# A change to a kernel

A Trainium2 kernel in raw Bass. Each change is traced through the code before it is run; then its result is given, and at the end why.

## The inputs

From the reference program:

~~~python
kernel_name = 'mk_sandwich_d1_jaxref_r4_6e304d'
~~~

The reference program's inputs, by name, type and shape:

~~~text
L0_attn_x: float32 [8, 1024, 256]
L0_attn_norm_w: float32 [256]
L0_attn_in_proj_w: float32 [256, 1024]
L0_attn_conv_w: float32 [512, 1, 4]
L0_attn_conv_b: float32 [512]
L0_attn_A_log: float32 [512, 16]
L0_attn_D: float32 [512]
L0_attn_x_proj_w: float32 [512, 33]
L0_attn_dt_proj_w: float32 [1, 512]
L0_attn_dt_proj_b: float32 [512]
L0_attn_out_proj_w: float32 [512, 256]
L0_ffn_gate_weight: float32 [16, 256]
L0_ffn_e_bias: float32 [16]
L0_ffn_gate_proj: float32 [16, 128, 256]
L0_ffn_up_proj: float32 [16, 128, 256]
L0_ffn_down_proj: float32 [16, 256, 128]
~~~

## The kernel

This version passes the check below. Parts that the changes do not touch are left out, as marked.

~~~python
from contextlib import ExitStack
import numpy as np
import concourse.bass as bass
from concourse import mybir
F32 = mybir.dt.float32
I32 = mybir.dt.int32
ALU = mybir.AluOpType
ACT = mybir.ActivationFunctionType
AX = mybir.AxisListType
P = 128
BATCH, SEQ, DM = (8, 1024, 256)
DI, NS, TAPS = (512, 16, 4)
NE, NG, DE, TOPK, TOPG = (16, 4, 128, 4, 2)
CH = 512
TB = CH // P
KM = DM // P
MT = DI // P
HALVES = SEQ // CH
NC = BATCH * HALVES
SG = 4
CB = P // SG
NSIG = NS // SG
NBETA = P // CB
GPC = MT * NSIG
NGRP = NC * GPC
HIST = TAPS - 1
NH, NTH, NWD = (3, 4, 4)
DVE_CONV = (0, 1)
PE_CONV = (2, 3)
MOFF = 10
LATE2 = GPC - MOFF
LN_EPS, RMS_EPS = (1e-05, 1e-06)
RSQRT_MAGIC = float(1597463007)
RSQRT_K = 0.375 ** 0.5
assert NSIG == 4 and NBETA == 4 and MT == 4 and NE == GPC and KM == 2 and TB == 4
FILLS = ['b2', 'k2', 'r0', 'r1', 'b3', 'k3', 'z0', 'xp', 'x0', 'x1', 'rt', 'db', 'ct', 'z1', 'z2', 'z3', 'xT0', 'xT1', 'b0', 'b1']
E_FILLS = ('xT0', 'xT1', 'b0', 'b1')
FIRST_FILLS = ['b2', 'b3', 'k2', 'k3', 'z0', 'xp', 'db', 'z1', 'z2', 'z3', 'xT0', 'xT1', 'b0', 'b1']
P_FILLS = ('r0', 'r1', 'x0', 'x1', 'rt', 'ct')
FREED_BY = dict(xT0='xT0', xT1='xT1', b0='tap0', b1='tap1', b2='raw2', b3='raw3', k2='tap2', k3='tap3', z0='z0', z1='z1', z2='z2', z3='z3', xp='xd', db='dt', r0='rev0', r1='rev1', x0='x2T0', x1='x2T1', rt='ex', ct='cmT')
def in_e(p):
    return 0 <= p + 2 < NC
def in_f(p):
    return 0 <= p + 1 < NC
def in_p(p):
    return 0 <= p - 1 < NC
def fills_of(p):
    if p == -1:
        return FIRST_FILLS
    return [f for f in FILLS if (in_e(p) if f in E_FILLS else in_p(p) if f in P_FILLS else in_f(p))]
FILL_NO = {pf: k for k, pf in enumerate([(p, f) for p in range(-2, NC + 1) for f in fills_of(p)])}
FILL_AT = {k: pf for pf, k in FILL_NO.items()}
NFP = 5
def bank_no(p, f):
    return FILL_NO[p, f] % NFP if p < 0 else 0
def rsqrt_names(tag):
    return [f'{tag}_{s}' for s in ('guess', 'a0', 't0', 'q0', 'y0', 'a1', 't1', 'y1')]
class Steps:
    def __init__(self, sem, names, first=None):
        self.sem, self.names, self.per, self.first = (sem, names, len(names), first or names)
        assert len(set(names)) == len(names) and set(names) == set(self.first)
    def at(self, c, name):
        return c * self.per + (self.names if c else self.first).index(name) + 1
def sandwich_kernel(nc, x, w_in, w_out, w_gu, w_dn, w_x, w_rt, cols, alog, ebias, consts, sel_dt, out):
    with ExitStack() as ctx:
        def sb(name, shape, dt=F32):
            return ctx.enter_context(nc.sbuf_tensor(name, shape, dt))
        def pb(name):
            return ctx.enter_context(nc.psum_tensor(name, [P, 512], F32))
        def sem(name):
            return ctx.enter_context(nc.semaphore(name))
        def scratch(name, shape):
            return nc.dram_tensor(name, shape, F32, kind='Internal').ap()
# ... lines 74 to 77 left out
        def tokens(t, c):
            return t.rearrange('(c b p) h -> c p b h', b=TB, p=P)[c]
        def channels(t, c):
            return t.rearrange('(c m p) t -> c p m t', m=MT, p=P)[c]
# ... lines 82 to 88 left out
        A = sb('A', [P, GPC * NBETA])
# ... lines 90 to 103 left out
        DX = sb('DX', [P, MT, CH])
# ... lines 105 to 107 left out
        R = flat[:, 0:8 * TB * NE].rearrange('p (k e) -> p k e', k=8)
        my = sb('my', [P, TB, DM])[:, :, :]
        xd_cm = sb('xd_cm', [64 + NE, CH])
        xd, cmT = (xd_cm[0:2 * NS + 1, :], xd_cm[64:64 + NE, :])
        XB = sb('XB', [P, MT, HIST + CH])
        dt = XB[:, :, HIST:HIST + CH]
        XC = sb('XC', [P, 2, MT, CH])
        SZ = sb('SZ', [P, 2, MT, CH])
        e_s = sb('e_s', [P, TB])
        n_sq = sb('n_sq', [P, 3 * TB])
        n_v = sb('n_v', [P, 4 * TB])
        n_a = sb('n_a', [P, 4 * TB])
        n_nm = sb('n_nm', [P, 4, 4 * TB])
        n_rs = sb('n_rs', [P, 4, 4 * TB])
        n_nb = sb('n_nb', [P, 4, 4 * TB])
        dtr = sb('dtr', [P, 2, NBETA, CH])
        dxr = sb('dxr', [P, 2, NBETA, CH])
        Bb = sb('Bb', [P, NSIG, CH])
        Cb = sb('Cb', [P, NSIG, CH])
        hs = sb('hs', [P, NH, NBETA, CH])
        carry = sb('carry', [P, GPC * NBETA])
        x1 = sb('x1', [P, 2, TB, DM])
        x2T = sb('x2T', [P, 2, KM, CH])
        p_s = sb('p_s', [P, TB])
        b_s = sb('b_s', [P, TB])
        p_w = sb('p_w', [P, 3, TB])
        p_nb = sb('p_nb', [P, TB])
        top8 = sb('top8', [P, TB, 8])
        comb = sb('comb', [P, TB * NE])
        picked = sb('picked', [P, TB, NE + 1])
        th = sb('th', [P, NTH, CH])
        cmb = sb('cmb', [P, 2, CH])
        z_s = sb('z_s', [P, 3, TB])
        z_w = sb('z_w', [P, 3, TB])
        z_nb = sb('z_nb', [P, TB])
        dA = [pb('dA0'), pb('dA1')]
        Y, Gp, Up, FP = (pb('Y'), pb('Gp'), pb('Up'), pb('FP'))
        MY = [pb('MY0'), pb('MY1')]
        banks = [FP, Gp, Up, MY[0], MY[1]]
        n_dve = Steps(sem('n_dve'), rsqrt_names('r') + ['nb'])
        e_act = Steps(sem('e_act'), ['sum', 'nm', 'sq', 'var', 'xr'])
        f_act = Steps(sem('f_act'), ['xT0', 'xT1', 'raw0', 'tap0', 'raw1', 'tap1', 'raw2', 'tap2', 'raw3', 'tap3', 'z0', 'silu_x', 'xd', 'dt', 'z1', 'z2', 'z3'],
            ['xT0', 'xT1', 'raw0', 'tap0', 'raw1', 'tap1', 'raw2', 'raw3', 'tap2', 'tap3', 'silu_x', 'z0', 'xd', 'dt', 'z1', 'z2', 'z3'])
        s_gate = sem('s_gate')
        f_dve = Steps(sem('f_dve'), [f'c{k}{m}' for m in DVE_CONV for k in range(HIST)] + ['hist', 'dx'])
        fp_full = sem('fp_full')
        s_u, s_dA, s_h, s_keep, s_c, s_y, y_gate = (sem(k) for k in ('s_u', 's_dA', 's_h', 's_keep', 's_c', 's_y', 'y_gate'))
        route = ['score', 'sfc', 'ps', 'hs', 'gs', 'geq', 'ggt', 'gq', 'gr', 'tmp', 'top', 'le', 'eq', 'nle', 'cs', 'ok', 'oke', 'sel', 'w', 'ws', 'wr']
        p_dve = Steps(sem('p_dve'), rsqrt_names('q') + ['Bnb'] + route)
        p_act = Steps(sem('p_act'), ['xn0', 'xn1', 'rev0', 'nm0', 'rev1', 'nm1', 'sq', 'var', 'ro', 'sq2', 'var2', 'x2', 'x2T0', 'x2T1', 'ex', 'sig', 'comb', 'cmT'])
        m_g, m_u, m_d, m_th, m_v, m_w, m_a = (sem(k) for k in ('m_g', 'm_u', 'm_d', 'm_th', 'm_v', 'm_w', 'm_a'))
        z_act = Steps(sem('z_act'), ['my', 'nm', 'sq', 'var', 'zn'])
        z_dve = Steps(sem('z_dve'), rsqrt_names('r') + ['nb'])
        ld_w, ld_w2, w_act, w_dve = (sem(k) for k in ('ld_w', 'ld_w2', 'w_act', 'w_dve'))
        ld_xin = sem('ld_xin')
        ld_x = [sem(f'ld_x{k}') for k in range(2)]
        ld_dt = [sem(f'ld_dt{k}') for k in range(2)]
        ld_dx = [sem(f'ld_dx{k}') for k in range(4)]
        ld_B = [sem(f'ld_B{s}') for s in range(NSIG)]
        ld_C = [sem(f'ld_C{s}') for s in range(NSIG)]
        ld_cm = [sem(f'ld_cm{k}') for k in range(2)]
        ld_wd = [sem(f'ld_wd{k}') for k in range(NWD)]
        st_dt, st_dx, st_xd, st_cm = (sem(k) for k in ('st_dt', 'st_dx', 'st_xd', 'st_cm'))
        st_out = [sem(f'st_out{k}') for k in range(2)]
        dt_0, dx_0, st_dt0, st_dx0 = (sem(k) for k in ('dt_0', 'dx_0', 'st_dt0', 'st_dx0'))
        x1_sum, out_sum, z_add = (sem(k) for k in ('x1_sum', 'out_sum', 'z_add'))
        block = ctx.enter_context(nc.Block())
        early = [(Cst, consts), (Cols, cols), (Win, w_in), (A, alog), (Wx, w_x), (SelDt, sel_dt)]
        late = [(Wout, w_out), (Wrt, w_rt), (Ebias, ebias), (Wgu, w_gu)]
        def bank(p, f):
            return banks[bank_no(p, f)]
        def filled(p, f):
            return FILL_NO[p, f] + 1
        slots = {GPC + MOFF + q: [q] for q in range(NC * NE)}
        last = GPC * (NC - 1) + MOFF
        for G in range(last, last + NE):
            slots[G] = []
        for e in range(NE):
            slots[last + (e // 2 if e < 2 * LATE2 else e - LATE2 + 4)].append((NC - 2) * NE + e)
        def experts_at(G):
            return slots.get(G, [])
        def groups():
            for p in range(-2, NC + 2):
                for g in range(GPC):
                    yield (p, g, p * GPC + g)
        @block.sync
        def _(sp):
            def load_weights(lot, done):
                for t, src in lot:
                    sp.dma_start(t[tuple((slice(None) for _ in src.shape))], src).then_inc(done, 16)
            def load_xin(c):
                if c > 0:
                    sp.wait_ge(fp_full, filled(c - 3, 'xT1'))
                sp.dma_start(xin[:, :, :], tokens(x, c)).then_inc(ld_xin, 16)
            def load_dt(M):
                if M == 0:
                    sp.wait_ge(st_dt0, 16)
                elif M == 1:
                    sp.wait_ge(st_dt, 16)
                elif M % MT == 0:
                    sp.wait_ge(st_dt, 16 * (M // MT + 1))
                if M >= 2:
                    sp.wait_ge(s_dA, (M - 1) * NSIG * NBETA)
                src = dt_d.rearrange('(M c b) t -> M c (b t)', b=NBETA, c=CB)[M]
                sp.dma_start(dtr[:, M % 2, :, :].rearrange('p b t -> p (b t)'), src.unsqueeze(1).broadcast_to([CB, SG, NBETA * CH])).then_inc(ld_dt[M % 2], 16)
# ... lines 213 to 223 left out
            def load_B(c, s):
                if s == 0:
                    sp.wait_ge(st_xd, 16 * (c + 1))
                if c > 0:
                    sp.wait_ge(s_u, c * GPC - NSIG + s + 1)
                src = bc_d.rearrange('(c k s g) t -> c k s g t', c=NC, k=2, s=NSIG)[c, 0, s]
                sp.dma_start(Bb[:, s, :], src.unsqueeze(0).broadcast_to([CB, SG, CH])).then_inc(ld_B[s], 16)
            def load_C(c, s):
                if c > 0:
                    sp.wait_ge(s_c, c * GPC - NSIG + s + 1)
                src = bc_d.rearrange('(c k s g) t -> c k s g t', c=NC, k=2, s=NSIG)[c, 1, s]
                sp.dma_start(Cb[:, s, :], src.unsqueeze(0).broadcast_to([CB, SG, CH])).then_inc(ld_C[s], 16)
            def load_cm(q):
                if q % NE == 0:
                    sp.wait_ge(st_cm, 16 * (q // NE + 1))
                if q >= 2:
                    sp.wait_ge(m_a, q - 1)
                sp.dma_start(cmb[:, q % 2, :], cm_d[q].partition_broadcast(P)).then_inc(ld_cm[q % 2], 16)
            def load_wd(q):
                if q >= NWD:
                    sp.wait_ge(m_d, q - NWD + 1)
                sp.dma_start(Wdn[:, q % NWD, :], w_dn[:, q % NE, :]).then_inc(ld_wd[q % NWD], 16)
# ... lines 246 to 265 left out
                load_C(0, 1)
                load_B(0, 3)
            load_xin(0)
            load_weights(early, ld_w)
            for p, g, G in groups():
                c = p + 1
                for q in experts_at(G - 1):
                    load_cm(q)
                for q in experts_at(G):
                    load_wd(q)
                if p == -1 and g == 8:
                    first_part()
                if in_f(p) and p >= 0:
                    if g == 8:
                        sp.wait_ge(f_act.sem, f_act.at(c, 'xd'))
                        sp.dma_start(bc_d.rearrange('(c r) t -> c r t', c=NC)[c], xd[0:2 * NS, :]).then_inc(st_xd, 16)
                    if g == 10:
                        sp.wait_ge(f_act.sem, f_act.at(c, 'dt'))
                        sp.dma_start(channels(dt_d, c), dt).then_inc(st_dt, 16)
                    if g == 11:
                        sp.wait_ge(f_dve.sem, f_dve.at(c, 'dx'))
                        sp.dma_start(channels(dx_d, c), DX[:, :, :]).then_inc(st_dx, 16)
                if in_p(p) and g == 10:
                    sp.wait_ge(p_act.sem, p_act.at(p - 1, 'cmT'))
                    sp.dma_start(cm_d.rearrange('(c e) t -> c e t', c=NC)[p - 1], cmT[:, :]).then_inc(st_cm, 16)
                if 0 <= p < NC:
                    M = p * MT
                    if g in (4, 8):
                        load_dt(M + g // NSIG + 1)
                        load_dx(M + g // NSIG + 1, 0)
                        load_dx(M + g // NSIG + 1, 1)
                    if g in (0, 1):
                        load_C(p, g + 2)
                if in_f(p) and p >= 0 and g >= 12:
                    load_B(c, g - 12)
                if in_p(p) and p < NC and g == 7:
                    sp.wait_ge(x1_sum, p)
                    sp.dma_start(tokens(out, p - 1), x1[:, (p - 1) % 2, :, :]).then_inc(st_out[(p - 1) % 2], 16)
                if g == 14 and p - 2 == NC - 1:
                    sp.wait_ge(z_add, 1)
                    sp.dma_start(tokens(out, NC - 1), my).then_inc(st_out[(NC - 1) % 2], 16)
                if g == 1 and 0 < p + 2 < NC:
                    load_xin(p + 2)
                if in_f(p) and p >= 0 and g == 13:
                    load_dt(c * MT)
                    load_dx(c * MT, 0)
                    load_dx(c * MT, 1)
                if in_f(p) and p >= 0 and g == 14:
                    load_C(c, 0)
                if g == 15:
                    if 0 <= p < NC:
                        if p >= 2:
                            sp.wait_ge(st_out[p % 2], 16 * (p // 2))
                            sp.wait_ge(p_act.sem, p_act.at(p - 2, 'x2'))
                        sp.dma_start(x1[:, p % 2, :, :], tokens(x, p)).then_inc(ld_x[p % 2], 16)
                    if in_f(p) and p >= 0:
                        load_C(c, 1)
                if 0 <= p < NC and g == 0:
                    load_dt(p * MT + 1)
                    load_dx(p * MT + 1, 0)
                    load_dx(p * MT + 1, 1)
                if p == 0 and g == 2:
                    load_weights(late, ld_w2)
            for k in range(2):
                sp.wait_ge(st_out[k], 16 * (NC // 2))
            sp.wait_ge(out_sum, 16 * (NC - 1))
        @block.tensor
        def _(pe):
            pe.wait_ge(ld_w, 16 * len(early))
            def bank_free(p, f):
                k = max((n for n in range(FILL_NO[p, f]) if bank_no(*FILL_AT[n]) == bank_no(p, f)), default=None)
                if k is not None:
                    p0, f0 = FILL_AT[k]
                    if f0 in P_FILLS:
                        pe.wait_ge(p_act.sem, p_act.at(p0 - 1, FREED_BY[f0]))
                    else:
                        pe.wait_ge(f_act.sem, f_act.at(p0 + (2 if f0 in E_FILLS else 1), FREED_BY[f0]))
            def e_turn(p, q):
                c = p + 2
                bank_free(p, f'xT{q}')
                if q == 0:
                    pe.wait_ge(e_act.sem, e_act.at(c, 'xr'))
                for b in range(TB):
                    mm = pe.transpose(bank(p, f'xT{q}')[:, b * P:(b + 1) * P], xin[:, b, q * P:(q + 1) * P], ident)
                mm.then_inc(fp_full, 1)
            def f_in(p, f):
                c = p + (2 if f in E_FILLS else 1)
                bank_free(p, f)
                if f == 'b0':
                    pe.wait_ge(f_act.sem, f_act.at(c, 'xT1'))
                    if c == 0:
                        pe.wait_ge(w_dve, 1)
                c0 = (int(f[1]) + (MT if f[0] == 'z' else 0)) * P
                for q in range(KM):
                    mm = pe.matmul(bank(p, f)[:, :], Win[:, q, c0:c0 + P], xT[:, q, :], start=q == 0, stop=q == KM - 1)
                mm.then_inc(fp_full, 1)
            def f_conv(p, m):
                c = p + 1
                bank_free(p, f'k{m}')
                pe.wait_ge(f_act.sem, f_act.at(c, f'raw{m}'))
                if m == PE_CONV[0] and c > 0:
                    pe.wait_ge(f_dve.sem, f_dve.at(c - 1, 'hist'))
                if m == PE_CONV[0] and c == 0:
                    pe.wait_ge(w_dve, 2)
                for k in range(TAPS):
                    mm = pe.matmul(bank(p, f'k{m}')[:, :], Kdiag[:, PE_CONV.index(m) * TAPS + k, :], XB[:, m, k:k + CH], start=k == 0, stop=k == TAPS - 1)
                mm.then_inc(fp_full, 1)
            def f_x(p):
                c = p + 1
                bank_free(p, 'xp')
                pe.wait_ge(f_act.sem, f_act.at(c, 'silu_x'))
                for m in range(MT):
                    mm = pe.matmul(bank(p, 'xp')[0:2 * NS + 1, :], Wx[:, m, :], XC[:, c % 2, m, :], start=m == 0, stop=m == MT - 1)
                mm.then_inc(fp_full, 1)
            def f_dt(p):
                c = p + 1
                bank_free(p, 'db')
                pe.wait_ge(f_act.sem, f_act.at(c, 'xd'))
                pe.matmul(bank(p, 'db')[:, :], SelDt[:, :], xd[:, :], start=True, stop=True).then_inc(fp_full, 1)
            def p_out(p, k):
                c = p - 1
                bank_free(p, f'r{k}')
                if k == 0:
                    pe.wait_ge(p_act.sem, p_act.at(c, 'xn1'))
                    pe.wait_ge(y_gate, (c + 1) * MT)
                for b in (2 * k, 2 * k + 1):
                    o = FP[:, (b % 2) * DM:(b % 2 + 1) * DM]
                    for m in range(MT):
                        pe.matmul(o, SZ[:, c % 2, m, b * P:(b + 1) * P], Wout[:, m, :], start=m == 0, stop=False)
                    mm = pe.matmul(o, ident, rn[:, b, :], start=False, stop=True)
                mm.then_inc(fp_full, 1)
            def p_turn(p, q):
                c = p - 1
                bank_free(p, f'x{q}')
                if q == 0:
                    pe.wait_ge(p_act.sem, p_act.at(c, 'x2'))
                for b in range(TB):
                    mm = pe.transpose(FP[:, b * P:(b + 1) * P], rn[:, b, q * P:(q + 1) * P], ident)
                mm.then_inc(fp_full, 1)
            def p_route(p):
                c = p - 1
                bank_free(p, 'rt')
                pe.wait_ge(p_act.sem, p_act.at(c, 'x2T1'))
                for b in range(TB):
                    for q in range(KM):
                        mm = pe.matmul(FP[:, b * NE:(b + 1) * NE], x2T[:, c % 2, q, b * P:(b + 1) * P], Wrt[:, q, :], start=q == 0, stop=q == KM - 1)
                mm.then_inc(fp_full, 1)
            def p_comb(p):
                c = p - 1
                bank_free(p, 'ct')
                pe.wait_ge(p_act.sem, p_act.at(c, 'comb'))
                for b in range(TB):
                    mm = pe.transpose(FP[0:NE, b * P:(b + 1) * P], comb[:, b * NE:(b + 1) * NE], ident)
                mm.then_inc(fp_full, 1)
            def gate(q):
                c, e = divmod(q, NE)
                if e == 0:
                    pe.wait_ge(p_act.sem, p_act.at(c, 'x2T1'))
                if q >= 1:
                    pe.wait_ge(m_v, q)
                for k in range(KM):
                    mm = pe.matmul(Gp[:, :], Wgu[:, k, e, 0:DE], x2T[:, c % 2, k, :], start=k == 0, stop=k == KM - 1)
                mm.then_inc(m_g, 1)
            def up(q):
                c, e = divmod(q, NE)
                if q >= 1:
                    pe.wait_ge(m_w, q)
                for k in range(KM):
                    mm = pe.matmul(Up[:, :], Wgu[:, k, e, DE:2 * DE], x2T[:, c % 2, k, :], start=k == 0, stop=k == KM - 1)
                mm.then_inc(m_u, 1)
            def down(q):
                c, e = divmod(q, NE)
                pe.wait_ge(m_a, q + 1)
                pe.wait_ge(ld_wd[q % NWD], 16 * (q // NWD + 1))
                if e == 0 and c > 0:
                    pe.wait_ge(z_act.sem, z_act.at(c - 1, 'my'))
                for b in range(TB):
                    mm = pe.matmul(MY[b // 2][:, (b % 2) * DM:(b % 2 + 1) * DM], th[:, q % NTH, b * P:(b + 1) * P], Wdn[:, q % NWD, :], start=e == 0 and b % 2 == 0, stop=e == NE - 1 and b % 2 == 1)
                mm.then_inc(m_d, 1)
# ... lines 445 to 453 left out
                pe.wait_ge(s_c, G + 1)
                for beta in range(NBETA):
                    mm = pe.matmul(Y[beta * CB:(beta + 1) * CB, :], sel_y, hs[:, G % NH, beta, :], start=False, stop=s == NSIG - 1, tile_position=(0, beta * CB))
                mm.then_inc(s_y, 1)
            def first_part():
                e_turn(-2, 0)
                e_turn(-2, 1)
                f_in(-2, 'b0')
                f_in(-2, 'b1')
                f_in(-1, 'b2')
                f_in(-1, 'b3')
                f_conv(-1, 2)
                f_conv(-1, 3)
                f_in(-1, 'z0')
                f_x(-1)
                f_dt(-1)
                for m in range(1, MT):
                    f_in(-1, f'z{m}')
                e_turn(-1, 0)
                e_turn(-1, 1)
                f_in(-1, 'b0')
                f_in(-1, 'b1')
            first_part()
            for p, g, G in groups():
                if p < 0:
                    continue
                F, R_ = (in_f(p), in_p(p))
                now = experts_at(G)
                if p == 1 and g == 2:
                    pe.wait_ge(ld_w2, 16 * len(late))
                if 0 <= G - 2 < NGRP:
                    add_states(G - 2)
                if now:
                    gate(now[0])
                    up(now[0])
                if F and g in (0, 4, 5, 11):
                    f_in(p, {0: 'b2', 4: 'b3', 5: 'z0', 11: 'z2'}[g])
                if F and g == 9:
                    f_dt(p)
                if F and g == 7:
                    f_x(p)
                if R_ and g in (2, 3):
                    p_out(p, g - 2)
                if R_ and g == 8:
                    p_turn(p, 1)
                if R_ and g == 10:
                    p_comb(p)
                if in_e(p) and g == 13:
                    e_turn(p, 1)
                if in_e(p) and g in (14, 15):
                    f_in(p, f'b{g - 14}')
                for q in experts_at(G - 2):
                    down(q)
                if R_ and g == 7:
                    p_turn(p, 0)
                if R_ and g == 8:
                    p_route(p)
                if F and g in (0, 4):
                    f_conv(p, PE_CONV[g // 4])
                if F and g in (10, 11):
                    f_in(p, {10: 'z1', 11: 'z3'}[g])
                if in_e(p) and g == 12:
                    e_turn(p, 0)
                if len(now) == 2:
                    gate(now[1])
                    up(now[1])
        @block.scalar
        def _(act):
            def decay(h):
                G, beta = divmod(h, NBETA)
                M = G // NSIG
                if h % (NSIG * NBETA) == 0:
                    act.wait_ge(ld_dt[M % 2], 16 * (M // 2 + 1))
                if h >= 2:
                    act.wait_ge(s_h, h - 1)
                k = h % (GPC * NBETA)
                act.activation(dA[h % 2][:, :], dtr[:, M % 2, beta, :], ACT.Exp, scale=A[:, k:k + 1]).then_inc(s_dA, 1)
            def tanh(q):
                act.wait_ge(m_g, q + 1)
                if q >= NTH:
                    act.wait_ge(m_d, q - NTH + 1)
                act.activation(th[:, q % NTH, :], Gp[:, :], ACT.Tanh, scale=0.5).then_inc(m_th, 1)
            def squares(x, sq, nm, waste):
                for b in range(TB):
                    ins = act.activation(waste[b], x[:, b, :], ACT.Square, bias=nm[:, b:b + 1], accum_out=sq[:, b:b + 1])
                return ins
            def variance(v, sq):
                return act.activation(v, sq, ACT.Copy, scale=1.0 / DM, bias=LN_EPS)
            dx_half = [flat[:, (TB + b) * DM:(TB + b + 1) * DM] for b in range(TB)]
            xb_half = [XB[:, b // 2, HIST + b % 2 * DM:HIST + (b % 2 + 1) * DM] for b in range(TB)]
            def e_sums(c):
                act.wait_ge(ld_xin, 16 * (c + 1))
                for b in range(TB):
                    ins = act.activation(xin[:, b, :], xin[:, b, :], ACT.Copy, accum_out=e_s[:, b:b + 1])
                ins.then_inc(e_act.sem, 1)
            def e_squares(c):
                if c >= 2:
                    act.wait_ge(st_dx, 16 * min(c - 1, NC))
                act.wait_ge(e_act.sem, e_act.at(c, 'sum'))
                act.activation(n_nm[:, c % 4, 0:2 * TB].rearrange('p (k b) -> p k b', k=2), e_s[:, :].unsqueeze(1).broadcast_to([P, 2, TB]), ACT.Copy, scale=-1.0 / DM).then_inc(e_act.sem, 1)
                act.wait_ge(e_act.sem, e_act.at(c, 'nm'))
                squares(xin, n_sq[:, 0:TB], n_nm[:, c % 4, TB:2 * TB], dx_half).then_inc(e_act.sem, 1)
                act.wait_ge(e_act.sem, e_act.at(c, 'sq'))
                act.activation(n_v[:, 0:TB], n_sq[:, 0:TB], ACT.Copy, scale=(1.0 + RMS_EPS) / DM, bias=LN_EPS * RMS_EPS)
                variance(n_v[:, TB:2 * TB], n_sq[:, 0:TB]).then_inc(e_act.sem, 1)
            def e_norm(c):
                act.wait_ge(n_dve.sem, n_dve.at(c, 'nb'))
                for b in range(TB):
                    ins = act.activation(xin[:, b, :], xin[:, b, :], ACT.Identity, scale=n_rs[:, c % 4, b:b + 1], bias=n_nb[:, c % 4, b:b + 1])
                ins.then_inc(e_act.sem, 1)
            def e_xT(p, q):
                act.wait_ge(fp_full, filled(p, f'xT{q}'))
                act.activation(xT[:, q, :], bank(p, f'xT{q}')[:, :], ACT.Copy).then_inc(f_act.sem, 1)
            def f_b(p, m):
                c = p + (2 if m in DVE_CONV else 1)
                act.wait_ge(fp_full, filled(p, f'b{m}'))
                if m == 0 and c > 0:
                    act.wait_ge(f_dve.sem, f_dve.at(c - 1, 'dx'))
                    act.wait_ge(st_dt, 16 * c)
                act.activation(XB[:, m, HIST:], bank(p, f'b{m}')[:, :], ACT.Copy).then_inc(f_act.sem, 1)
                if m in DVE_CONV:
                    if c >= 2:
                        act.wait_ge(s_y, (c - 2) * GPC + m * NSIG + 1)
                    act.activation(XC[:, c % 2, m, :], bank(p, f'b{m}')[:, :], ACT.Identity, scale=conv_w[:, m, HIST:HIST + 1], bias=conv_b[:, m:m + 1]).then_inc(f_act.sem, 1)
            def f_tap(p, m):
                c = p + 1
                act.wait_ge(fp_full, filled(p, f'k{m}'))
                if c >= 2:
                    act.wait_ge(s_y, (c - 2) * GPC + m * NSIG + 1)
                act.activation(XC[:, c % 2, m, :], bank(p, f'k{m}')[:, :], ACT.Identity, bias=conv_b[:, m:m + 1]).then_inc(f_act.sem, 1)
            def f_z(p, m):
                c = p + 1
                act.wait_ge(fp_full, filled(p, f'z{m}'))
                act.activation(SZ[:, c % 2, m, :], bank(p, f'z{m}')[:, :], ACT.Copy).then_inc(f_act.sem, 1)
            def f_silu(p):
                c = p + 1
                act.wait_ge(f_dve.sem, f_dve.at(c, f'c{HIST - 1}{DVE_CONV[-1]}'))
                act.wait_ge(f_act.sem, f_act.at(c, f'tap{PE_CONV[-1]}'))
                act.activation(XC[:, c % 2, :, :], XC[:, c % 2, :, :], ACT.Silu).then_inc(f_act.sem, 1)
            def f_silu_z(p):
                c = p + 1
                act.wait_ge(f_act.sem, f_act.at(c, 'z3'))
                act.activation(SZ[:, c % 2, :, :], SZ[:, c % 2, :, :], ACT.Silu).then_inc(s_gate, 1)
            def f_xd(p):
                c = p + 1
                act.wait_ge(fp_full, filled(p, 'xp'))
                if c > 0:
                    act.wait_ge(st_xd, 16 * c)
                act.activation(xd[:, :], bank(p, 'xp')[0:2 * NS + 1, :], ACT.Copy).then_inc(f_act.sem, 1)
            def f_softplus(p):
                c = p + 1
                act.wait_ge(fp_full, filled(p, 'db'))
                act.wait_ge(f_dve.sem, f_dve.at(c, 'hist'))
                for m in range(MT):
                    ins = act.activation(dt[:, m, :], bank(p, 'db')[:, :], ACT.Softplus, scale=dt_w[:, m:m + 1], bias=dt_b[:, m:m + 1])
                    if c == 0 and m == 0:
                        ins.then_inc(dt_0, 1)
                ins.then_inc(f_act.sem, 1)
            def keep_ends(G):
                k = G % GPC * NBETA
                act.wait_ge(s_h, (G + 1) * NBETA)
                act.activation(carry[:, k:k + NBETA], hs[:, G % NH, :, CH - 1], ACT.Copy).then_inc(s_keep, 1)
            def p_xn(p, k):
                c = p - 1
                if k == 0:
                    act.wait_ge(ld_x[c % 2], 16 * (c // 2 + 1))
                    act.wait_ge(n_dve.sem, n_dve.at(c, 'nb'))
                    act.wait_ge(st_dx, 16 * min(p + 1, NC))
                for b in (2 * k, 2 * k + 1):
                    ins = act.activation(rn[:, b, :], x1[:, c % 2, b, :], ACT.Identity, scale=n_rs[:, c % 4, TB + b:TB + b + 1], bias=n_nb[:, c % 4, TB + b:TB + b + 1])
                ins.then_inc(p_act.sem, 1)
            def p_rev(p, k):
                act.wait_ge(fp_full, filled(p, f'r{k}'))
                for b in (2 * k, 2 * k + 1):
                    ins = act.activation(rn[:, b, :], FP[:, b % 2 * DM:(b % 2 + 1) * DM], ACT.Copy, accum_out=p_s[:, b:b + 1])
                ins.then_inc(p_act.sem, 1)
            def p_squares(p, k):
                c = p - 1
                act.wait_ge(p_act.sem, p_act.at(c, f'rev{k}'))
                nm = n_nm[:, (p + 2) % 4, 2 * TB:3 * TB]
                act.activation(nm[:, 2 * k:2 * k + 2], p_s[:, 2 * k:2 * k + 2], ACT.Copy, scale=-1.0 / DM).then_inc(p_act.sem, 1)
                act.wait_ge(e_act.sem, e_act.at(min(p + 2, NC - 1), 'sq'))
                act.wait_ge(p_act.sem, p_act.at(c, f'nm{k}'))
                for b in (2 * k, 2 * k + 1):
                    ins = act.activation(dx_half[b], rn[:, b, :], ACT.Square, bias=nm[:, b:b + 1], accum_out=n_sq[:, TB + b:TB + b + 1])
                if k == 1:
                    ins.then_inc(p_act.sem, 1)
                    act.wait_ge(p_act.sem, p_act.at(c, 'sq'))
                    variance(n_v[:, 2 * TB:3 * TB], n_sq[:, TB:2 * TB]).then_inc(p_act.sem, 1)
            def p_squares2(p):
                act.wait_ge(x1_sum, p)
                squares(x1[:, (p - 1) % 2, :, :], b_s, n_nm[:, (p - 1) % 4, TB:2 * TB], dx_half).then_inc(p_act.sem, 1)
                act.wait_ge(p_act.sem, p_act.at(p - 1, 'sq2'))
                variance(p_w[:, 0, :], b_s[:, :]).then_inc(p_act.sem, 1)
            def p_ro(p):
                c = p - 1
                act.wait_ge(n_dve.sem, n_dve.at(p + 2, 'nb'))
                for b in range(TB):
                    ins = act.activation(rn[:, b, :], rn[:, b, :], ACT.Identity, scale=n_rs[:, (p + 2) % 4, 2 * TB + b:2 * TB + b + 1], bias=n_nb[:, (p + 2) % 4, 2 * TB + b:2 * TB + b + 1])
                ins.then_inc(p_act.sem, 1)
            def p_x2(p):
                c = p - 1
                act.wait_ge(p_dve.sem, p_dve.at(c, 'Bnb'))
                for b in range(TB):
                    ins = act.activation(rn[:, b, :], x1[:, c % 2, b, :], ACT.Identity, scale=p_w[:, 1, b:b + 1], bias=p_nb[:, b:b + 1])
                ins.then_inc(p_act.sem, 1)
            def p_x2T(p, k):
                c = p - 1
                act.wait_ge(fp_full, filled(p, f'x{k}'))
                if k == 0 and c >= 2:
                    act.wait_ge(m_u, (c - 1) * NE)
                act.activation(x2T[:, c % 2, k, :], FP[:, :], ACT.Copy).then_inc(p_act.sem, 1)
            def p_sig(p):
                c = p - 1
                act.wait_ge(fp_full, filled(p, 'rt'))
                act.activation(R[:, 0, :], FP[:, 0:TB * NE], ACT.Exp, scale=-1.0).then_inc(p_act.sem, 1)
                act.wait_ge(p_act.sem, p_act.at(c, 'ex'))
                act.activation(R[:, 0, :], R[:, 0, :], ACT.Copy, bias=1.0).then_inc(p_act.sem, 1)
            def p_comb(p):
                c = p - 1
                act.wait_ge(p_dve.sem, p_dve.at(c, 'wr'))
                if c > 0:
                    act.wait_ge(fp_full, filled(p - 1, 'ct'))
                for b in range(TB):
                    ins = act.activation(comb[:, b * NE:(b + 1) * NE], picked[:, b, 0:NE], ACT.Copy, scale=R[:, 7, 2 * TB + b:2 * TB + b + 1])
                ins.then_inc(p_act.sem, 1)
            def p_cmT(p):
                act.wait_ge(fp_full, filled(p, 'ct'))
                if p >= 2:
                    act.wait_ge(st_cm, 16 * (p - 1))
                act.activation(cmT[:, :], FP[0:NE, :], ACT.Copy, scale=0.5).then_inc(p_act.sem, 1)
            def z_my(c):
                p = c + 2
                act.wait_ge(m_d, (c + 1) * NE)
                if c > 0:
                    act.wait_ge(out_sum, 16 * c)
                for b in range(TB):
                    ins = act.activation(my[:, b, :], MY[b // 2][:, b % 2 * DM:(b % 2 + 1) * DM], ACT.Copy, accum_out=z_s[:, 0, b:b + 1])
                ins.then_inc(z_act.sem, 1)
            def z_squares(c):
                if c < NC - 2:
                    act.wait_ge(st_dx, 16 * min(c + 4, NC))
                    nm, sq, waste, v = (n_nm[:, (c + 5) % 4, 3 * TB:], n_sq[:, 2 * TB:], dx_half, n_v[:, 3 * TB:])
                else:
                    act.wait_ge(st_dt, 16 * NC)
                    act.wait_ge(f_dve.sem, f_dve.at(NC - 1, 'dx'))
                    nm, sq, waste, v = (z_s[:, 2, :], z_s[:, 1, :], xb_half, z_w[:, 0, :])
                act.wait_ge(z_act.sem, z_act.at(c, 'my'))
                act.activation(nm, z_s[:, 0, :], ACT.Copy, scale=-1.0 / DM).then_inc(z_act.sem, 1)
                act.wait_ge(z_act.sem, z_act.at(c, 'nm'))
                squares(my, sq, nm, waste).then_inc(z_act.sem, 1)
                act.wait_ge(z_act.sem, z_act.at(c, 'sq'))
                variance(v, sq).then_inc(z_act.sem, 1)
            def z_norm(c):
                if c < NC - 2:
                    act.wait_ge(n_dve.sem, n_dve.at(c + 5, 'nb'))
                    rs, nb = (t[:, (c + 5) % 4, 3 * TB:] for t in (n_rs, n_nb))
                else:
                    act.wait_ge(z_dve.sem, z_dve.at(c - (NC - 2), 'nb'))
                    rs, nb = (z_w[:, 1, :], z_nb)
                for b in range(TB):
                    ins = act.activation(my[:, b, :], my[:, b, :], ACT.Identity, scale=rs[:, b:b + 1], bias=nb[:, b:b + 1])
                ins.then_inc(z_act.sem, 1)
            def first_part():
                e_sums(0)
                e_squares(0)
                act.wait_ge(ld_w, 16 * len(early))
                act.activation(A[:, :], A[:, :], ACT.Exp).then_inc(w_act, 1)
                e_norm(0)
                e_xT(-2, 0)
                e_xT(-2, 1)
                f_b(-2, 0)
                f_b(-2, 1)
                f_b(-1, 2)
                f_b(-1, 3)
                e_sums(1)
                e_squares(1)
                act.activation(comb[:, 0:1], Cols[:, 0:1], ACT.Silu)
                f_tap(-1, 2)
                f_tap(-1, 3)
                f_silu(-1)
                e_norm(1)
                f_z(-1, 0)
                act.activation(comb[:, 1:2], Cols[:, 0:1], ACT.Softplus)
                f_xd(-1)
                f_softplus(-1)
                for m in range(1, MT):
                    f_z(-1, m)
                f_silu_z(-1)
                act.wait_ge(w_dve, 3)
                decay(0)
                decay(1)
                e_xT(-1, 0)
                e_xT(-1, 1)
            first_part()
            for p, g, G in groups():
                if p < 0:
                    continue
                F, R_ = (in_f(p), in_p(p))
                if 0 <= p < NC:
                    decay(G * NBETA + 2)
                    decay(G * NBETA + 3)
                if len(experts_at(G - 1)) == 2:
                    tanh(experts_at(G - 1)[1])
                if R_ and g in (3, 4):
                    p_rev(p, g - 3)
                if R_ and g == 4:
                    p_squares(p, 1)
                if R_ and g == 8:
                    p_x2T(p, 0)
                if R_ and g == 9:
                    p_sig(p)
                if F and g == 5:
                    f_tap(p, PE_CONV[1])
                if F and g in (11, 12):
                    f_z(p, {11: 1, 12: 3}[g])
                if R_ and g == 7:
                    p_x2(p)
                if in_e(p) and g == 13:
                    e_xT(p, 1)
                if 0 <= p + 2 < NC and g == 3:
                    e_squares(p + 2)
                if g == 15 and 0 <= p - 2 < NC - 2:
                    z_squares(p - 2)
                if g == 5 and 0 <= p - 3 < NC - 2:
                    z_norm(p - 3)
                if g == 12 and NC - 2 <= p - 2 < NC:
                    z_squares(p - 2)
                if 0 <= G + 1 < NGRP:
                    decay((G + 1) * NBETA)
                    decay((G + 1) * NBETA + 1)
                if experts_at(G):
                    tanh(experts_at(G)[0])
                if 0 <= p < NC and p % HALVES < HALVES - 1:
                    keep_ends(G)
                if p == 0 and g == 0:
                    f_b(-1, 0)
                    f_b(-1, 1)
                if F and g in (0, 4):
                    f_b(p, 2 + g // 4)
                if F and g == 1:
                    f_tap(p, PE_CONV[0])
                if R_ and g in (0, 1):
                    p_xn(p, g)
                if 0 <= p + 2 < NC and g == 2:
                    e_sums(p + 2)
                if R_ and g == 3:
                    p_squares(p, 0)
                if R_ and g == 5:
                    p_squares2(p)
                if R_ and g == 4:
                    p_ro(p)
                if F and g == 5:
                    f_z(p, 0)
                if F and g == 6:
                    f_silu(p)
                if F and g == 7:
                    f_xd(p)
                if R_ and g == 8:
                    p_x2T(p, 1)
                if in_e(p) and g == 8:
                    e_norm(p + 2)
                if F and g == 9:
                    f_softplus(p)
                if R_ and g == 9:
                    p_comb(p)
                if R_ and g == 10:
                    p_cmT(p)
                if F and g == 11:
                    f_z(p, 2)
                if g == 11 and 0 <= p - 2 < NC:
                    z_my(p - 2)
                if g == 12 and NC - 2 <= p - 2 < NC:
                    z_norm(p - 2)
                if in_e(p) and g == 12:
                    e_xT(p, 0)
                if F and g == 13:
                    f_silu_z(p)
                if in_e(p) and g in (14, 15):
                    f_b(p, g - 14)
        @block.gpsimd
        def _(pool):
            def weigh(q):
                pool.wait_ge(m_w, q + 1)
                pool.wait_ge(ld_cm[q % 2], 16 * (q // 2 + 1))
                pool.tensor_tensor(th[:, q % NTH, :], th[:, q % NTH, :], cmb[:, q % 2, :], ALU.mult).then_inc(m_a, 1)
            def add_out(c):
                pool.wait_ge(z_act.sem, z_act.at(c, 'zn'))
                pool.wait_ge(st_out[c % 2], 16 * (c // 2 + 1))
                pool.dma_start(tokens(out, c), my, accum_op=ALU.add).then_inc(out_sum, 16)
            def read_out(G):
                c, m, s = (G // GPC, G // NSIG % MT, G % NSIG)
                if m == 0:
                    pool.wait_ge(ld_C[s], 16 * (c + 1))
                if c % HALVES < HALVES - 1:
                    pool.wait_ge(s_keep, c // HALVES * GPC + G % GPC + 1)
                else:
                    pool.wait_ge(s_h, (G + 1) * NBETA)
                pool.tensor_tensor(hs[:, G % NH, :, :], hs[:, G % NH, :, :], Cb[:, s, :].unsqueeze(1).broadcast_to([P, NBETA, CH]), ALU.mult).then_inc(s_c, 1)
            for p, g, G in groups():
                if g == 10 and 0 <= p - 3 < NC - 2:
                    add_out(p - 3)
                if g == 13 and p - 2 == NC - 2:
                    add_out(p - 2)
                if 0 <= G < NGRP:
                    pool.wait_ge(s_u, G + 1)
                for q in experts_at(G - 2):
                    weigh(q)
                if 0 <= G - 1 < NGRP:
                    read_out(G - 1)
        @block.vector
        def _(dve):
            def prepare():
                dve.wait_ge(ld_w, 16 * len(early))
                for q in range(KM):
                    ins = dve.tensor_scalar(Win[:, q, :], Win[:, q, :], norm_w[:, q:q + 1], None, ALU.mult)
                ins.then_inc(w_dve, 1)
                for m in range(MT):
                    dve.tensor_scalar(Ddiag[:, m, :], to_y, d_col[:, m:m + 1], None, ALU.mult)
# ... lines 873 to 881 left out
                def done(name):
                    dve.wait_ge(steps.sem, steps.at(c, f'{tag}_{name}'))
# ... lines 884 to 899 left out
            def norms(p):
                i = p + 2
                E, R_, Z = (i < NC, in_p(p), 0 <= p - 3 < NC - 2)
                c0, c1 = (0 if E else 2 * TB, (4 if Z else 3 if R_ else 2) * TB)
                if E:
                    dve.wait_ge(e_act.sem, e_act.at(i, 'var'))
                if Z:
                    dve.wait_ge(z_act.sem, z_act.at(p - 3, 'var'))
                if R_:
                    dve.wait_ge(p_act.sem, p_act.at(p - 1, 'var'))
                newton(n_dve, i, 'r', n_v[:, c0:c1], n_rs[:, i % 4, c0:c1], n_a[:, c0:c1])
                dve.tensor_tensor(n_nb[:, i % 4, c0:c1], n_nm[:, i % 4, c0:c1], n_rs[:, i % 4, c0:c1], ALU.mult).then_inc(n_dve.sem, 1)
# ... lines 912 to 921 left out
            def keep_history(p):
                c = p + 1
                dve.wait_ge(f_dve.sem, f_dve.at(c, f'c{HIST - 1}{DVE_CONV[-1]}'))
                dve.wait_ge(fp_full, filled(p, f'k{PE_CONV[-1]}'))
                if c % HALVES < HALVES - 1:
                    dve.tensor_scalar(XB[:, :, 0:HIST], XB[:, :, CH:CH + HIST], 1.0, None, ALU.mult).then_inc(f_dve.sem, 1)
                else:
                    dve.memset(XB[:, :, 0:HIST], 0.0).then_inc(f_dve.sem, 1)
            def f_dx(p):
# ... lines 931 to 935 left out
                if in_p(p):
                    dve.wait_ge(p_act.sem, p_act.at(p - 1, 'comb'))
                if c == 0:
                    dve.tensor_tensor(DX[:, 1:, :], dt[:, 1:, :], XC[:, 0, 1:, :], ALU.mult).then_inc(f_dve.sem, 1)
# ... lines 940 to 964 left out
            def y_out(G):
                c, m = (G // GPC, G // NSIG % MT)
                dve.wait_ge(s_y, G + 1)
                if m == 0:
                    dve.wait_ge(s_gate, c + 1)
                dve.tensor_tensor(SZ[:, c % 2, m, :], Y[:, :], SZ[:, c % 2, m, :], ALU.mult).then_inc(y_gate, 1)
            def p_scale2(p):
                c = p - 1
                dve.wait_ge(p_act.sem, p_act.at(c, 'var2'))
                newton(p_dve, c, 'q', p_w[:, 0, :], p_w[:, 1, :], p_w[:, 2, :])
                dve.tensor_tensor(p_nb[:, :], n_nm[:, c % 4, TB:2 * TB], p_w[:, 1, :], ALU.mult).then_inc(p_dve.sem, 1)
            NGB = TB * NG
# ... lines 977 to 993 left out
            def route_groups(p):
                c = p - 1
                def done(name):
                    dve.wait_ge(p_dve.sem, p_dve.at(c, name))
                dve.wait_ge(p_act.sem, p_act.at(c, 'sig'))
                dve.reciprocal(score, den).then_inc(p_dve.sem, 1)
                done('score')
# ... lines 1001 to 1019 left out
                def done(name):
                    dve.wait_ge(p_dve.sem, p_dve.at(c, name))
# ... lines 1022 to 1043 left out
            def expert_gate(q):
                dve.wait_ge(m_th, q + 1)
                dve.scalar_tensor_tensor(out=th[:, q % NTH, :], in0=th[:, q % NTH, :], scalar=1.0, in1=Gp[:, :], op0=ALU.add, op1=ALU.mult).then_inc(m_v, 1)
            def expert_up(q):
                dve.wait_ge(m_u, q + 1)
                dve.wait_ge(m_v, q + 1)
                dve.tensor_tensor(th[:, q % NTH, :], Up[:, :], th[:, q % NTH, :], ALU.mult).then_inc(m_w, 1)
            def z_scale(c):
                k = c - (NC - 2)
                dve.wait_ge(z_act.sem, z_act.at(c, 'var'))
                newton(z_dve, k, 'r', z_w[:, 0, :], z_w[:, 1, :], z_w[:, 2, :])
                dve.tensor_tensor(z_nb[:, :], z_s[:, 2, :], z_w[:, 1, :], ALU.mult).then_inc(z_dve.sem, 1)
            def add_x1(c):
                dve.wait_ge(p_act.sem, p_act.at(c, 'ro'))
                dve.wait_ge(ld_x[c % 2], 16 * (c // 2 + 1))
                dve.tensor_tensor(x1[:, c % 2, :, :], rn, x1[:, c % 2, :, :], ALU.add).then_inc(x1_sum, 1)
            def last_out():
                dve.wait_ge(z_act.sem, z_act.at(NC - 1, 'zn'))
                dve.tensor_tensor(my, my, x1[:, (NC - 1) % 2, :, :], ALU.add).then_inc(z_add, 1)
            for p, g, G in groups():
                F, R_ = (in_f(p), in_p(p))
                S = 0 <= p < NC
# ... lines 1066 to 1083 left out
                if F and g in (2, 3):
                    conv(p, g - 2)
                if g == 4 and (R_ or 0 <= p + 2 < NC):
                    norms(p)
                    if p == -2:
                        prepare()
                if R_ and g == 5:
                    add_x1(p - 1)
                if R_ and g == 6:
                    p_scale2(p)
                if R_ and g == 9:
                    route_groups(p)
                    route_experts(p)
# ... lines 1097 to 1108 left out
def kernel(**inputs):
# ... lines 1110 to 1126 left out
    not_first = np.tile((np.arange(NE) > 0).astype(np.float32), TB).reshape(1, -1)
    sel_dt = np.zeros((2 * NS + 1, P), np.float32)
    sel_dt[2 * NS] = 1.0
    arrays = dict(x=np.ascontiguousarray(g['attn_x'].reshape(BATCH * SEQ, DM)), w_in=tiles(w_in), w_out=tiles(w_out), w_gu=tiles(np.concatenate([gate, up], axis=2)), w_dn=np.ascontiguousarray(g['ffn_down_proj'].transpose(2, 0, 1)), w_x=tiles(g['attn_x_proj_w'][:, order]), w_rt=tiles(np.ascontiguousarray(g['ffn_gate_weight'].T)), cols=np.concatenate([conv, col(g['attn_conv_b']), col(g['attn_dt_proj_w']), col(g['attn_dt_proj_b']), col(g['attn_D']), tiles(g['attn_norm_w'].reshape(DM, 1))[:, :, 0]], axis=1), alog=alog, ebias=np.broadcast_to(np.tile(g['ffn_e_bias'], TB), (P, TB * NE)), consts=np.concatenate([eye, np.repeat(np.eye(CB, dtype=np.float32), SG, axis=0), np.broadcast_to(before_g, (P, NG * NG)), np.broadcast_to(not_first, (P, TB * NE)), eye[:, y_order]], axis=1), sel_dt=sel_dt)
    nc = bacc.Bacc('TRN2', target_bir_lowering=False, num_devices=1, dynamic_dma_scratch_size=2048)
    feed, args = ({}, [])
    for name, a in arrays.items():
        a = np.ascontiguousarray(a)
        feed[f'in_{name}'] = a
        args.append(nc.dram_tensor(f'in_{name}', a.shape, mybir.dt.from_np(a.dtype), kind='ExternalInput').ap())
    o = nc.dram_tensor('out_0', (BATCH * SEQ, DM), F32, kind='ExternalOutput').ap()
# ... lines 1138 to 1141 left out
~~~

## The check

Each version is built for the chip and then run in the instruction-level simulator with its race detector on. The run must end, and the outputs must be finite and agree with the reference within bounds. A version can fail by a data race, a semaphore race, a deadlock, NaN or inf, wrong values, a read of memory that it has not written, or a refusal by the build. The simulator fills memory that was never written with NaN and refuses most reads of bytes that still belong to an earlier tile.

## Change 1, to the kernel above

~~~diff
--- before.py
+++ after.py
@@ -154,7 +154,7 @@
         s_u, s_dA, s_h, s_keep, s_c, s_y, y_gate = (sem(k) for k in ('s_u', 's_dA', 's_h', 's_keep', 's_c', 's_y', 'y_gate'))
         route = ['score', 'sfc', 'ps', 'hs', 'gs', 'geq', 'ggt', 'gq', 'gr', 'tmp', 'top', 'le', 'eq', 'nle', 'cs', 'ok', 'oke', 'sel', 'w', 'ws', 'wr']
         p_dve = Steps(sem('p_dve'), rsqrt_names('q') + ['Bnb'] + route)
-        p_act = Steps(sem('p_act'), ['xn0', 'xn1', 'rev0', 'nm0', 'rev1', 'nm1', 'sq', 'var', 'ro', 'sq2', 'var2', 'x2', 'x2T0', 'x2T1', 'ex', 'sig', 'comb', 'cmT'])
+        p_act = Steps(sem('p_act'), ['xn0', 'xn1', 'rev0', 'rev1', 'nm0', 'nm1', 'sq', 'var', 'ro', 'sq2', 'var2', 'x2', 'x2T0', 'x2T1', 'ex', 'sig', 'comb', 'cmT'])
         m_g, m_u, m_d, m_th, m_v, m_w, m_a = (sem(k) for k in ('m_g', 'm_u', 'm_d', 'm_th', 'm_v', 'm_w', 'm_a'))
         z_act = Steps(sem('z_act'), ['my', 'nm', 'sq', 'var', 'zn'])
         z_dve = Steps(sem('z_dve'), rsqrt_names('r') + ['nb'])
@@ -304,7 +304,7 @@
                 if g == 14 and p - 2 == NC - 1:
                     sp.wait_ge(z_add, 1)
                     sp.dma_start(tokens(out, NC - 1), my).then_inc(st_out[(NC - 1) % 2], 16)
-                if g == 1 and 0 < p + 2 < NC:
+                if g == 0 and 0 < p + 2 < NC:
                     load_xin(p + 2)
                 if in_f(p) and p >= 0 and g == 13:
                     load_dt(c * MT)
@@ -492,18 +492,20 @@
                     f_dt(p)
                 if F and g == 7:
                     f_x(p)
-                if R_ and g in (2, 3):
-                    p_out(p, g - 2)
+                if R_ and g == 2:
+                    p_out(p, 0)
                 if R_ and g == 8:
                     p_turn(p, 1)
                 if R_ and g == 10:
                     p_comb(p)
                 if in_e(p) and g == 13:
-                    e_turn(p, 1)
+                    e_turn(p, 0)
                 if in_e(p) and g in (14, 15):
                     f_in(p, f'b{g - 14}')
                 for q in experts_at(G - 2):
                     down(q)
+                if R_ and g == 2:
+                    p_out(p, 1)
                 if R_ and g == 7:
                     p_turn(p, 0)
                 if R_ and g == 8:
@@ -512,8 +514,8 @@
                     f_conv(p, PE_CONV[g // 4])
                 if F and g in (10, 11):
                     f_in(p, {10: 'z1', 11: 'z3'}[g])
-                if in_e(p) and g == 12:
-                    e_turn(p, 0)
+                if in_e(p) and g == 13:
+                    e_turn(p, 1)
                 if len(now) == 2:
                     gate(now[1])
                     up(now[1])
@@ -632,7 +634,6 @@
                 act.wait_ge(p_act.sem, p_act.at(c, f'rev{k}'))
                 nm = n_nm[:, (p + 2) % 4, 2 * TB:3 * TB]
                 act.activation(nm[:, 2 * k:2 * k + 2], p_s[:, 2 * k:2 * k + 2], ACT.Copy, scale=-1.0 / DM).then_inc(p_act.sem, 1)
-                act.wait_ge(e_act.sem, e_act.at(min(p + 2, NC - 1), 'sq'))
                 act.wait_ge(p_act.sem, p_act.at(c, f'nm{k}'))
                 for b in (2 * k, 2 * k + 1):
                     ins = act.activation(dx_half[b], rn[:, b, :], ACT.Square, bias=nm[:, b:b + 1], accum_out=n_sq[:, TB + b:TB + b + 1])
@@ -755,10 +756,10 @@
                     decay(G * NBETA + 3)
                 if len(experts_at(G - 1)) == 2:
                     tanh(experts_at(G - 1)[1])
-                if R_ and g in (3, 4):
-                    p_rev(p, g - 3)
-                if R_ and g == 4:
-                    p_squares(p, 1)
+                if R_ and g == 1:
+                    p_xn(p, 1)
+                if R_ and g == 3:
+                    p_rev(p, 1)
                 if R_ and g == 8:
                     p_x2T(p, 0)
                 if R_ and g == 9:
@@ -769,12 +770,8 @@
                     f_z(p, {11: 1, 12: 3}[g])
                 if R_ and g == 7:
                     p_x2(p)
-                if in_e(p) and g == 13:
+                if in_e(p) and g == 14:
                     e_xT(p, 1)
-                if 0 <= p + 2 < NC and g == 3:
-                    e_squares(p + 2)
-                if g == 15 and 0 <= p - 2 < NC - 2:
-                    z_squares(p - 2)
                 if g == 5 and 0 <= p - 3 < NC - 2:
                     z_norm(p - 3)
                 if g == 12 and NC - 2 <= p - 2 < NC:
@@ -793,12 +790,19 @@
                     f_b(p, 2 + g // 4)
                 if F and g == 1:
                     f_tap(p, PE_CONV[0])
-                if R_ and g in (0, 1):
-                    p_xn(p, g)
-                if 0 <= p + 2 < NC and g == 2:
+                if R_ and g == 0:
+                    p_xn(p, 0)
+                if 0 <= p + 2 < NC and g == 1:
                     e_sums(p + 2)
+                if R_ and g == 2:
+                    p_rev(p, 0)
+                if g == 2 and 1 <= p < NC:
+                    f_silu_z(p - 1)
                 if R_ and g == 3:
                     p_squares(p, 0)
+                    p_squares(p, 1)
+                if 0 <= p + 2 < NC and g == 3:
+                    e_squares(p + 2)
                 if R_ and g == 5:
                     p_squares2(p)
                 if R_ and g == 4:
@@ -825,10 +829,10 @@
                     z_my(p - 2)
                 if g == 12 and NC - 2 <= p - 2 < NC:
                     z_norm(p - 2)
-                if in_e(p) and g == 12:
+                if g == 12 and 0 <= p - 2 < NC - 2:
+                    z_squares(p - 2)
+                if in_e(p) and g == 13:
                     e_xT(p, 0)
-                if F and g == 13:
-                    f_silu_z(p)
                 if in_e(p) and g in (14, 15):
                     f_b(p, g - 14)
         @block.gpsimd
~~~

### Trace

1. Hunks in order.
- (a) `p_act` names: `rev1` now comes before `nm0`. Touches the meaning of semaphore values 4 and 5 of each 18.
- (b) SP issues `load_xin(p + 2)` at g 0 instead of g 1 (`xin`, `ld_xin`).
- (c) PE issues both `p_out` halves at g 2, the second after the `down` loop (FP, `fp_full`).
- (d) PE issues `e_turn(p, 0)` and `e_turn(p, 1)` at g 13, one before and one after `down`.
- (e) `p_squares` loses its wait on `e_act` 'sq' (`dx_half`).
- (f) ACT early part: `p_xn(1)` at g 1, `p_rev(1)` at g 3, `e_xT(1)` at g 14. `e_squares` and the g 15 `z_squares` leave this part.
- (g) ACT late part: `p_xn(0)` g 0, `e_sums` g 1, `p_rev(0)` then `f_silu_z(p - 1)` g 2, both `p_squares` then `e_squares` g 3.
- (h) `z_squares` goes to g 12 late, `e_xT(0)` to g 13, and the old `f_silu_z` goes.

2. Does the ACT order match the new `p_act` list? ACT's program gives xn0 (g 0), xn1 (g 1), rev0 (g 2 late), rev1 (g 3 early), nm0, then nm1, sq, var (g 3 late), ro (g 4). For c=0 the values are 1 to 9 in that order. `p_squares(p, 0)` waits for rev0 = 3, increments to 5, and waits for nm0 = 5. `p_squares(p, 1)` waits for rev1 = 4, gives 6, waits, then 7 and 8. From 'sq2' on the positions are unchanged. The list matches.

3. Does the PE fill order still match `FILLS`? g 0: b2, k2. g 2: r0, r1. g 4: b3, k3. g 5: z0. g 7: xp, x0. g 8: x1, rt. g 9: db. g 10: ct, z1. g 11: z2, z3. g 13: xT0, xT1. g 14 and 15: b0, b1. This equals `FILLS`, so every `filled` number is right.

4. Can r1 overwrite FP while rev0 reads it? `bank_free(p, 'r1')` waits for `p_act.at(p-1, 'rev0')`. The second half reads `rn` blocks 2 and 3, while rev0 writes blocks 0 and 1. b3 waits for 'rev1' through `FREED_BY`, now value 4 and incremented by that very step. No bank conflict.

5. Can g 2 lock up? PE's r0 waits for `y_gate` 4p, and ACT now blocks in g 2 late on r0, before its g 3 decays. The DVE place of `y_out(16p-1)` is left out, and so is part of `add_states`. Could `y_out` sit behind DVE work needing the g 3 decays h+2 and h+3? `add_states(16p)` is at PE g 2, ahead of r0. Y is one bank, so starting its new sum needs the old one read, and hs slot 0 (16p and 16p+3, NH=3) must be read by PE before the scan of 16p+3 overwrites it. A sound kernel therefore has `y_out(16p-1)` before that scan, and the scan is the consumer of those decays. The r0 chain then closes without ACT g 3.

6. r1 waits for rev0 and for the `down` ahead of it. That `down` handles `experts_at(G - 2)`: pool weighs them in its own step G after `s_u` G+1. None of this needs ACT's `p_rev(1)`, which comes after decays +2 and +3 of g 3. At p=16, g 2 is G=258: `slots` has groups 250 to 255 doubled, then 260 to 263, so experts at 256 and 258 are empty. No cycle.

7. g 13: `e_turn(p, 0)` waits for z3 on `f_act` (ACT g 12 early) and for xr (g 8). `e_turn(p, 1)` waits for xT0, at ACT g 13 late. Ahead of that ACT has decays, one `tanh` and `keep_ends`, fed by the DVE scan of g 13. `tanh` needs the gate issued early in PE g 13 and `m_d` q-3, a `down` of group G-4 issued at G-2. A second gate would be behind `e_turn`, but doubled groups begin at 250 (p=15), where `in_e` is false. `e_xT(1)` precedes b0 in g 14 on both queues. The writes to `xT` follow `fp_full` of xT0, which follows z3's matmuls; the Trainium skill (TensorE) states that matmuls complete in program order.

8. `load_xin` at g 0: for c=p+2 it waits for `filled(p - 1, 'xT1')`. For p=0 that is fill 15, bank 0, whose predecessor is fill 10, 'db', freed by 'dt'. It does not depend on `load_dt(1)`, which SP now issues afterwards. At p=-1 the wait is fill 1. `e_sums` waits for `ld_xin` 16(c+1), and the earlier `e_s` reader was itself waited for by 'nm'. The move is harmless.

9. The removed wait guarded `dx_half`: `e_squares` used to come before `p_squares`. Now `p_squares` comes first. Who wrote it last? At the previous step `e_squares`, `p_squares2` and `z_squares` each end with an ACT wait on their own 'sq', 'sq2' or 'sq'. The DX store is covered by `act.wait_ge(st_dx, 16 * min(p + 1, NC))` in `p_xn`. In the new direction, `p_squares(p, 1)` waits for 'sq' before `e_squares` starts, and block 0 and 1 squares are ahead of it; ACT's queue is strict FIFO. The wait is truly replaced.

10. `norms(p)` at DVE g 4 waits for the 'var' of `e_act`, `p_act` and `z_act.at(p - 3)`. All come from ACT g 3 or the previous step's g 12. Overwriting `n_v[2TB:3TB]` one group sooner is safe: `p_ro(p-1)` or `e_norm(p+1)` waited for the earlier 'nb'. For columns 3TB on, `z_norm(p - 3)` at g 5 waited for it. The `n_nm` slot (p+3)%4 was last used four steps before.

11. `f_silu_z(p - 1)` handles chunk c = p. p=1..15 gives fifteen increments after the first part's, total 16, in order. `y_out` for chunk p, m=0 needs `s_y` 16p+4, produced at PE g 5, and `s_gate` p+1, produced at ACT g 2. It waits for z3 of chunk p (ACT g 12 of step p-1). SZ[p%2] is not the slot that `p_out` reads, (p-1)%2. The next `f_z` at g 5 writes the other slot after the z0 fill, behind r0 and r1 in PE order. Counts and bytes hold.

12. `z_squares(p - 2)` at g 12 waits for `st_dx` 16·min(p+2, 16), the store SP issues at g 11 of this same step after 'dx'. Is ACT g 12 late before anything 'dx' needs? `f_dx` needs comb (ACT g 9) and dt (ACT g 9). Its call place is left out. Only a DVE position behind the g 13 scans, needing decays +2 and +3 of g 13, would close a cycle; SP taking 'dx' at g 11 speaks against that. SP's own waits before it (cmT at g 10, `m_a`, `m_d`) look at earlier groups. At p=15 the value 256 is already reached. `z_act` order stays my (g 11), nm, sq, var, then zn.

13. Every moved consumer keeps its wait, and names match issue order. The riskiest new access is `p_squares` writing `dx_half` without the removed wait, closed by `act.wait_ge(p_act.sem, p_act.at(c, 'sq'))` and the self-waits of the earlier squares. What remains is a hang in g 12 or g 2 through unseen DVE placement, which the printed lines make unlikely. The forecast is a pass.

Verdict before the run: it passes the check (chance of passing: 84 in 100).

### Result

The version passed the check.

## Why change 1 passed

A near version failed with a data race:

~~~text
RaceCondition: Single-core race (core 0)
READ(n_nm) without proper synchronization with prior op WRITE(n_nm) which is Activation instruction #209, but this READ is only synchronized with Activation instructions through #206.
Prior Instruction I-8737 : ACT Activation wait:S[p_act]>=3 out=[dt.float32@n_nm_set+56:[[64, 128], [1, 2]]] in=[dt.float32@p_s_set:[[4, 128], [1, 2]], 0, -0.00390625, 0] func=ActivationFunctionType.Copy  update:S[p_act]++1
[cut]
~~~

From that version to this one:

~~~diff
--- before.py
+++ after.py
@@ -155,5 +155,5 @@
         route = ['score', 'sfc', 'ps', 'hs', 'gs', 'geq', 'ggt', 'gq', 'gr', 'tmp', 'top', 'le', 'eq', 'nle', 'cs', 'ok', 'oke', 'sel', 'w', 'ws', 'wr']
         p_dve = Steps(sem('p_dve'), rsqrt_names('q') + ['Bnb'] + route)
-        p_act = Steps(sem('p_act'), ['xn0', 'xn1', 'rev0', 'nm0', 'rev1', 'nm1', 'sq', 'var', 'ro', 'sq2', 'var2', 'x2', 'x2T0', 'x2T1', 'ex', 'sig', 'comb', 'cmT'])
+        p_act = Steps(sem('p_act'), ['xn0', 'xn1', 'rev0', 'rev1', 'nm0', 'nm1', 'sq', 'var', 'ro', 'sq2', 'var2', 'x2', 'x2T0', 'x2T1', 'ex', 'sig', 'comb', 'cmT'])
         m_g, m_u, m_d, m_th, m_v, m_w, m_a = (sem(k) for k in ('m_g', 'm_u', 'm_d', 'm_th', 'm_v', 'm_w', 'm_a'))
         z_act = Steps(sem('z_act'), ['my', 'nm', 'sq', 'var', 'zn'])
~~~

The place most easily broken is the count behind `act.wait_ge(p_act.sem, p_act.at(c, f'nm{k}'))` in `p_squares`. ACT now issues `p_rev(p, 1)` early in g 3 and `p_squares(p, 0)` late in g 3, so the increments run xn0, xn1, rev0, rev1, nm0, nm1. The changed list has that order: for c=0, `at` gives nm0 = 5, the value that nm0's own increment produces.

The near version kept `'rev0', 'nm0', 'rev1'`. There `at(0, 'nm0')` is 4, which rev1's increment already meets, while the write of `n_nm` raises the semaphore to 5. The Square that takes `bias=nm[:, b:b + 1]` was then released by the wrong increment.

The message fits. The prior write waits for `S[p_act]>=3` (rev0), copies from `p_s`, and lands at offset 56 = 3·16 + 8, which is slot (1+2)%4 = 3, column 2·TB. That is nm0 at p=1. The read is likely block 0's Square; its line is cut.

The deciding rule comes from the code: `Steps.at` counts by list position, so the list must match issue order. The Trainium skill (VectorE) adds that a ScalarE accumulator output used as the next op's `scale` without a semaphore was read stale on trn2. A bias read of the near version on a chip was not run.

The trace in hindsight. The forecast was right. Step 2 decided it: it lists the issue order and gets rev1 = 4 and nm0 = 5, the two counts the near version had wrong; nm1 = 6 is the same in both lists. It did not say what the old list would have done.

Step 5 is false in a detail: "hs slot 0 (16p and 16p+3, NH=3)". The shared slot is 16p % 3, which is 1 at p=1; the argument survives. Step 10 is loose where it says that the `n_nm` slot (p+3)%4 was last used four steps before: its columns from 3TB on were written then but read by `norms(p - 3)` three steps before, and `p_squares2` reads other columns of that slot in the same step; the move is still safe.

Steps 5 and 12 rested on left-out placements of `y_out` and `f_dx`; the pass settles that neither g 2 nor g 12 hangs in the simulator. Step 13 named the `dx_half` write as riskiest, while the near run broke on `n_nm`. The pass also bears out step 9's replacement of the removed wait.

To carry over. When a change moves instructions that increment one semaphore whose wait values come from a list of names, write out the new issue order and compare it with the list entry by entry, above all where a self-wait guards a small per-partition operand such as a bias.
